# A change to a kernel

A Trainium2 kernel in raw Bass. Each change is traced through the code before it is run; then its result is given, and at the end why.

## The inputs

From the reference program:

~~~python
kernel_name = 'mk_xattn_ffn_d4_seqx_r4_c5ddf2'
~~~

The reference program's inputs, by name, type and shape:

~~~text
x: float32 [8, 256, 256]
ctx_768: float32 [8, 256, 192]
L0_xattn_Wv: float32 [128, 256]
L0_xattn_bv: float32 [128]
L0_xattn_Wt: float32 [128, 192]
L0_xattn_bt: float32 [128]
L0_ffn_shared_up: float32 [2, 128, 256]
L0_ffn_shared_down: float32 [2, 256, 128]
L0_ffn_routed_up: float32 [16, 128, 256]
L0_ffn_routed_down: float32 [16, 256, 128]
L0_ffn_router_w: float32 [16, 256]
L1_xattn_Wq: float32 [256, 1024]
L1_xattn_Wk: float32 [192, 1024]
L1_xattn_Wv: float32 [192, 1024]
L1_xattn_Wo: float32 [1024, 256]
L1_xattn_bo: float32 [256]
L1_ffn_w_gate: float32 [1024, 256]
L1_ffn_w_up: float32 [1024, 256]
L1_ffn_w_down: float32 [256, 1024]
L2_xattn_Wq: float32 [256, 512]
L2_xattn_Wk: float32 [192, 512]
L2_xattn_Wv: float32 [192, 512]
L2_xattn_Wo: float32 [512, 256]
L2_xattn_bo: float32 [256]
L2_ffn_Wv: float32 [256, 256]
L2_ffn_bv: float32 [256]
L2_ffn_Wg: float32 [8, 256]
L2_ffn_bg: float32 [8]
L2_ffn_Wp: float32 [8, 8, 256]
L2_ffn_alpha: float32 []
L2_ffn_g_r: float32 [8]
L2_ffn_b_r: float32 [8]
L2_ffn_g_c: float32 [8]
L2_ffn_b_c: float32 [8]
L2_ffn_W1: float32 [8, 32, 256]
L2_ffn_b1: float32 [8, 32]
L2_ffn_W2: float32 [8, 256, 32]
L2_ffn_b2: float32 [8, 256]
L3_xattn_W_d2v: float32 [256, 192]
L3_xattn_b_d2v: float32 [256]
L3_xattn_W_img: float32 [256, 256]
L3_xattn_b_img: float32 [256]
L3_xattn_W_txt: float32 [256, 256]
L3_xattn_b_txt: float32 [256]
L3_xattn_W_att0: float32 [128, 256]
L3_xattn_b_att0: float32 [128]
L3_xattn_W_att1: float32 [128, 256]
L3_xattn_b_att1: float32 [128]
L3_xattn_W_f1: float32 [1024, 512]
L3_xattn_b_f1: float32 [1024]
L3_xattn_W_f2: float32 [256, 1024]
L3_xattn_b_f2: float32 [256]
L3_ffn_Wr: float32 [256, 8]
L3_ffn_br: float32 [8]
L3_ffn_W1: float32 [8, 256, 1024]
L3_ffn_b1: float32 [8, 1024]
L3_ffn_W2: float32 [8, 1024, 256]
L3_ffn_b2: float32 [8, 256]
~~~

## The kernel

This version passes the check below. Parts that the changes do not touch are left out, as marked.

~~~python
import concourse.bass as bass
from concourse import mybir
from concourse.alu_op_type import AluOpType as ALU
from contextlib import ExitStack
F32 = mybir.dt.float32
BF16 = mybir.dt.bfloat16
F32R = mybir.dt.float32r
I32 = mybir.dt.int32
ACT = mybir.ActivationFunctionType
AX = mybir.AxisListType.X
ds = bass.ds
P = 128
D = 256
KD = D // P
DC = 192
B, S = 8, 256
T = B * S
NT = T // P
# ... lines 19 to 21 left out
HALF_C = DC - P
# ... lines 23 to 30 left out
class Order:
    def __init__(self, sem):
        self.sem, self.n, self.loop = sem, 0, None
# ... lines 34 to 39 left out
    def mark(self, ins):
        self.n += 1
        return ins.then_inc(self.sem, 1)
    def wait(self, eng):
        eng.wait_ge(self.sem, self.n if self.loop is None else self.loop[0] * self.loop[1] + self.n)
    def step(self, eng, ins):
        self.mark(ins)
        self.wait(eng)
# ... lines 48 to 53 left out
        outer, K.sem = K.sem, take
        emit(K)
        K.sem = outer
# ... lines 57 to 59 left out
def load_rows(eng, dst, src, sem):
    rows = src.shape[0]
    full = rows // P
    eng.dma_start(dst[:, 0:full, :], src[0:full * P, :].rearrange("(k p) n -> p k n", p=P)).then_inc(sem, 16)
    if rows % P:
        eng.dma_start(dst[0:rows % P, full, :], src[full * P:rows, :]).then_inc(sem, 16)
        return 32
    return 16
def start(K):
    nc, a = K.nc, K.a
    loaded, id0, zero_ok = K.sem("start_loaded"), K.sem("start_ident"), K.sem("start_zero")
    with nc.Block() as block:
        @block.sync
# ... lines 73 to 86 stand in the diff
            pool.memset(K.ones[:], 1.0)
            pool.memset(K.round[:], ROUND)
            pool.wait_ge(id0, 1)
            pool.affine_select(out=K.ident[:], in_=K.ident[:], compare_op=ALU.not_equal, fill=1.0, base=0,
                               pattern=[[-1, P]], channel_multiplier=1).then_inc(id0, 1)
            pool.wait_ge(id0, 2)
            pool.tensor_copy(K.identb[:], K.ident[:])
def finish(K):
    stored = K.sem("stored")
    with K.nc.Block() as block:
        @block.sync
        def _(sp):
            sp.dma_start(K.a["out"].rearrange("b (h p) d -> p (b h) d", p=P), K.X[:]).then_inc(stored, 16)
            sp.wait_ge(stored, 16)
def layernorm(K, name, load=None, quant=None, keep=None):
    nc, X, XT = K.nc, K.X, K.XT
    with ExitStack() as ctx:
        def sb(n, shape, dt=F32):
            return ctx.enter_context(nc.sbuf_tensor(f"{name}_{n}", shape, dt))
        G = TPC
# ... lines 107 to 121 left out
        with nc.Block() as block:
            if load:
                @block.sync
                def _(sp):
                    load(sp)
            if keep is not None:
                @block.gpsimd
                def _(pool):
                    with pool.Fori(0, NT // G) as g:
                        pool.wait_ge(xn_ready, G * (g + 1))
                        pool.tensor_copy(keep[:, ds(g * G, G), :], xn[:]).then_inc(kept, 1)
            @block.vector
            def _(dve):
                o = K.dve_order
                with dve.Fori(0, NT // G) as g:
                    for j in range(G):
                        dve.bn_stats(st[:, ds(g * G + j, 1), :], X[:, ds(g * G + j, 1), :]).then_inc(stats, 1)
# ... lines 139 to 149 left out
                with dve.Fori(0, NT // G) as g:
                    if quant:
# ... lines 152 to 161 left out
                        dve.tensor_scalar(xq[:], xr[:], ROUND, None, ALU.subtract).then_inc(q_ready, 1)
                        o.end(NT // G)
                    else:
                        for k in range(KD):
                            dve.wait_ge(t_done, KD * g + k + 1)
                            dve.tensor_copy(XT[:, k, ds(g * CH, CH)], K.bank[k][:]).then_inc(t_read, 1)
            @block.scalar
            def _(act):
# ... lines 170 to 172 left out
                with act.Fori(0, NT // G) as g:
# ... lines 174 to 176 left out
                    for j in range(G):
                        act.activation(xn[:, j, :], X[:, ds(g * G + j, 1), :], ACT.Identity,
                                       bias=nmr[:, ds(g * G + j, 1)], scale=rstd[:, ds(g * G + j, 1)]).then_inc(xn_ready, 1)
                    if quant:
                        for k in range(KD):
                            act.wait_ge(t_done, KD * g + k + 1)
                            act.activation(XQT[:, k, ds(g * CH, CH)], K.bank[k][:, 0:CH // 2].bitcast(BF16), ACT.Copy).then_inc(t_read, 1)
            @block.tensor
            def _(pe):
                src, ident = (xq, K.identb) if quant else (xn, K.ident)
# ... lines 187 to 198 left out
def l0_cosine(K):
    nc, a, X, XT, CT, bank = K.nc, K.a, K.X, K.XT, K.CT, K.bank
    HV = 128
    with ExitStack() as ctx:
        def sb(n, shape, dt=F32):
            return ctx.enter_context(nc.sbuf_tensor("l0x_" + n, shape, dt))
        wv, wt, bv, bt = sb("wv", [P, KD, HV]), sb("wt", [P, 2, HV]), sb("bv", [P, 1]), sb("bt", [P, 1])
        vT, tT, sq = sb("vT", [P, CH]), sb("tT", [P, CH]), sb("sq", [P, 2, CH])
        norm, rn, lim, cos = sb("norm", [P, 2 * TPC]), sb("rn", [P, 2 * TPC]), sb("lim", [P, TPC, S]), sb("cos", [P, TPC, S])
        loaded = K.sem("l0x_loaded")
        def load(sp):
            load_rows(sp, wv, a["L0_xattn_WvT"], loaded)
            load_rows(sp, wt, a["L0_xattn_WtT"], loaded)
            sp.dma_start(bv[:], a["L0_xattn_bv"].rearrange("(p a) -> p a", a=1)).then_inc(loaded, 16)
            sp.dma_start(bt[:], a["L0_xattn_bt"].rearrange("(p a) -> p a", a=1)).then_inc(loaded, 16)
            sp.wait_ge(loaded, 80)
# ... lines 215 to 244 left out
            def _(act):
                with act.Fori(0, NC) as c:
                    act.wait_ge(proj, c + 1)
                    act.wait_ge(dots, c)
                    act.activation(sq[:, 0, :], bank[0][:], ACT.Square, bias=bv[:]).then_inc(sides, 1)
                    act.activation(sq[:, 1, :], bank[1][:], ACT.Square, bias=bt[:]).then_inc(sides, 1)
                    act.activation(vT[:], bank[0][:], ACT.Identity, bias=bv[:]).then_inc(sides, 1)
                    act.activation(tT[:], bank[1][:], ACT.Identity, bias=bt[:]).then_inc(sides, 1)
                    act.wait_ge(norms, c + 1)
                    act.activation(norm[:], bank[2][:, 0:2 * TPC], ACT.Sqrt).then_inc(roots, 1)
# ... lines 255 to 287 left out
def router(K, name, E, k, w, bias, gates, mask, over_all, split=None):
    nc, XT, bank = K.nc, K.XT, K.bank
    with ExitStack() as ctx:
        def sb(n, shape, dt=F32):
            return ctx.enter_context(nc.sbuf_tensor(f"{name}_{n}", shape, dt))
# ... lines 293 to 297 left out
        logits, sh, xp, hi = (K.sem(f"{name}_{n}") for n in ("logits", "shifted", "exp", "hi"))
        with nc.Block() as block:
            @block.tensor
            def _(pe):
                for t in range(NT):
                    for kk in range(KD):
                        last = pe.matmul(bank[0][:, t * E:(t + 1) * E], XT[:, kk, t * P:(t + 1) * P], w[:, kk, :], start=kk == 0, stop=kk == 1)
                last.then_inc(logits, 1)
            @block.scalar
            def _(act):
                if split:
                    for kk in range(KD):
                        act.activation(split[0][:, kk, :], XT[:, kk, :], ACT.Copy).then_inc(hi, 1)
                act.wait_ge(sh, 1)
                act.activation(ex[:], ex[:], ACT.Exp).then_inc(xp, 1)
            if split:
                @block.gpsimd
                def _(pool):
                    for kk in range(KD):
                        pool.wait_ge(hi, kk + 1)
                        pool.tensor_tensor(split[1][:, kk, :], XT[:, kk, :], split[0][:, kk, :].bitcast(F32), ALU.subtract)
            @block.vector
            def _(dve):
# ... lines 321 to 324 left out
                raw = bank[0][:, 0:NT * E].rearrange("p (t e) -> p t e", e=E)
# ... lines 326 to 330 left out
                dve.tensor_tensor(ex[:], lg[:], mx[:].to_broadcast(every), ALU.subtract).then_inc(sh, 1)
# ... lines 332 to 346 left out
def small_experts(K, name, E, XH, XL, up, down, gates):
    nc, X, bank = K.nc, K.X, K.bank
    YB = bank[4:8]
    with ExitStack() as ctx:
        def sb(n, shape, dt=F32):
            return ctx.enter_context(nc.sbuf_tensor(f"{name}_{n}", shape, dt))
        wu, wd = [sb(f"wu{s}", [P, D]) for s in range(2)], [sb(f"wd{s}", [P, D]) for s in range(2)]
        wu_r = [[sb(f"wu{part}{s}", [P, D], F32R) for part in ("hi", "lo")] for s in range(2)]
        wd_r = [[sb(f"wd{part}{s}", [P, D], F32R) for part in ("hi", "lo")] for s in range(2)]
        h, h_hi, h_lo = sb("h", [P, 2, CH]), sb("hhi", [P, 2, CH], F32R), sb("hlo", [P, 2, CH], F32R)
        up_done, gelu_done, hi_done, lo_done, y_done, added, w_hi, w_ok = (
            K.sem(f"{name}_{n}") for n in ("updone", "gelu", "hi", "lo", "ydone", "added", "whi", "wok"))
        loaded = [K.sem(f"{name}_loaded{s}") for s in range(2)]
        def units(eng, body, lead=None):
# ... lines 361 to 372 left out
        with nc.Block() as block:
            @block.sync
            def _(sp):
                def load(e, s):
                    sp.dma_start(wu[s][:].rearrange("p (k n) -> p k n", k=KD), up[ds(e, 1), :, :].rearrange("e (k p) n -> p (e k) n", p=P)).then_inc(loaded[s], 16)
                    sp.dma_start(wd[s][:], down[ds(e, 1), :, :].rearrange("e p n -> p (e n)")).then_inc(loaded[s], 16)
                for s in range(2):
                    load(s, s)
                with sp.Fori(0, E // 2 - 1) as pair:
                    for s in range(2):
                        sp.wait_ge(w_ok, 2 * (pair * 2 + s + 1))
                        load(pair * 2 + 2 + s, s)
            @block.gpsimd
            def _(pool):
                pool.sem_inc(y_done, 2)
                def split(pair, s):
                    e = pair * 2 + s
                    pool.wait_ge(loaded[s], 32 * (pair + 1))
                    if not isinstance(pair, int) or pair > 0:
                        pool.wait_ge(y_done, NC * (e - 1) + 2)
                    pool.tensor_tensor(wu_r[s][0][:], wu[s][:], K.zero[:], ALU.add).then_inc(w_hi, 1)
                    pool.tensor_tensor(wd_r[s][0][:], wd[s][:], K.zero[:], ALU.add).then_inc(w_hi, 1)
                    pool.wait_ge(w_hi, 2 * (e + 1))
                    pool.tensor_tensor(wu_r[s][1][:], wu[s][:], wu_r[s][0][:].bitcast(F32), ALU.subtract).then_inc(w_ok, 1)
                    pool.tensor_tensor(wd_r[s][1][:], wd[s][:], wd_r[s][0][:].bitcast(F32), ALU.subtract).then_inc(w_ok, 1)
# ... lines 398 to 403 left out
            def _(pe):
                def hidden(pair, s, c, n):
# ... lines 406 to 408 left out
                    terms = [(w, x, k) for w, x in ((0, XH), (1, XH), (0, XL)) for k in range(KD)]
# ... lines 410 to 413 left out
                def outputs(pair, s, c, n):
# ... lines 415 to 417 left out
                    for j in range(TPC):
                        y = YB[c % 2 * 2 + j // 2][:, j % 2 * D:(j % 2 + 1) * D]
                        w = slice(j * P, (j + 1) * P)
# ... lines 421 to 426 left out
            def _(act):
                act.sem_inc(gelu_done, 2)
                def body(pair, s, c, n):
# ... lines 430 to 434 left out
                    act.activation(h_hi[:, c % 2, :], h[:, c % 2, :], ACT.Copy).then_inc(hi_done, 1)
                units(act, body)
            @block.vector
            def _(dve):
                dve.sem_inc(added, 2 * TPC)
                dve.sem_inc(lo_done, 2)
                def rest(pair, s, c, n):
                    dve.wait_ge(hi_done, n + 1)
                    dve.wait_ge(y_done, n + 1)
                    dve.tensor_tensor(h_lo[:, c % 2, :], h[:, c % 2, :], h_hi[:, c % 2, :].bitcast(F32), ALU.subtract).then_inc(lo_done, 1)
# ... lines 445 to 453 left out
def l0_ffn(K):
    nc, a = K.nc, K.a
    E, NS = 16, 2
    with ExitStack() as ctx:
        w = ctx.enter_context(nc.sbuf_tensor("l0f_wr", [P, KD, E], F32))
        gates = ctx.enter_context(nc.sbuf_tensor("l0f_gates", [P, NT, NS + E], F32))
        XH, XL = (ctx.enter_context(nc.sbuf_tensor("l0f_" + n, [P, KD, T], F32R)) for n in ("xh", "xl"))
        loaded = K.sem("l0f_loaded")
        def load(sp):
            load_rows(sp, w, a["L0_ffn_router_wT"], loaded)
            sp.wait_ge(loaded, 16)
        layernorm(K, "ln0f", load)
        with nc.Block() as block:
            @block.gpsimd
            def _(pool):
                pool.memset(gates[:, :, 0:NS], 1.0)
# ... lines 470 to 475 stand in the diff
    HP, G, QT = H // 2, H // 8, S // P
    Q = HP + 2 * G
    R = 2 * G + 1
    sc, tp, ob, pj = bank[0:2], bank[2:4], bank[4:6], bank[6:8]
# ... lines 480 to 503 stand in the diff
        o_read = [K.sem(f"{name}_oread{q}") for q in range(QT)]
        rs_done, zeroed = K.sem(name + "_rsdone"), K.sem(name + "_zeroed")
        EC, RC = 2, G - 1
        def schedule(eng, qkp, vp, main, drain, tail, order=None, per_trip=0):
            qkp(0)
            vp(0)
            with eng.Fori(0, B - 1) as b:
                if order:
                    order.begin(b, per_trip)
                main(b), qkp(b + 1), drain(b), vp(b + 1), tail(b)
                if order:
                    order.end(B - 1)
            main(B - 1), drain(B - 1), tail(B - 1)
        def nothing(b):
            pass
# ... lines 519 to 549 stand in the diff
                    pe.wait_ge(exp_done, 2 * n)
                    for q in range(QT):
                        last = pe.matmul(sc[h % 2][:, q * S:(q + 1) * S], qk[:, h // 2, (h % 2) * S + q * P:(h % 2) * S + (q + 1) * P],
                                         qk[:, h // 2, 2 * S:3 * S], start=True, stop=True)
                    last.then_inc(s_done, 1)
                def turn(b, h):
                    n = b * H + h
                    pe.wait_ge(exp_done, 2 * (n + 1) + EC)
                    pe.wait_ge(pt_ready, n)
                    for kt in range(2):
                        for q in range(QT):
                            c = (kt * QT + q) * P
                            last = pe.transpose(tp[h % 2][:, c:c + P], pr[:, h % 2, q, kt * P:(kt + 1) * P], K.ident[:])
                    last.then_inc(t_done, 1)
                def values(b, h):
                    n = b * H + h
                    g = h // 8
                    pe.wait_ge(pt_ready, n + 2)
                    if h == 0:
                        pe.wait_ge(pj_read, (b + 1) * Q + 1)
                    for q in range(QT):
                        if h % 8 == 0:
                            pe.wait_ge(o_read[q], b * R + g)
                        for kt in range(2):
                            c = (kt * QT + q) * P
                            last = pe.matmul(ob[q][:, (h % 8) * DH:(h % 8 + 1) * DH], pt[:, h % 2, c:c + P],
                                             v[:, kt, h * DH:(h + 1) * DH], start=kt == 0, stop=kt == 1)
                    last.then_inc(pv_done, 1)
                def main(b):
                    for h in range(H):
# ... lines 580 to 582 left out
                        if h >= 2:
                            values(b, h - 2)
                def drain(b):
                    turn(b, H - 1)
                    values(b, H - 2)
                    values(b, H - 1)
                def tail(b):
                    for g in range(G):
                        for q in range(QT):
                            pe.wait_ge(o_read[q], b * R + G + g)
                            for i in range(4):
                                last = pe.transpose(ob[q][:, i * P:(i + 1) * P], o[:, q, (g * 4 + i) * P:(g * 4 + i + 1) * P], K.ident[:])
# ... lines 595 to 604 stand in the diff
                act.sem_inc(pj_read, 1)
                act.sem_inc(exp_done, EC)
                def copy_qk(b):
                    act.wait_ge(s_done, H * b)
                    for p in range(HP):
                        act.wait_ge(pj_done, b * Q + p + 1)
                        for i in range(2):
                            r = slice(i * DH, (i + 1) * DH)
                            act.activation(qk[r, p, i * S:(i + 1) * S], pj[p % 2][r, 0:S], ACT.Copy, scale=DH ** -0.5)
                        act.activation(qk[:, p, 2 * S:3 * S], pj[p % 2][:, S:2 * S], ACT.Copy).then_inc(pj_read, 1)
                def copy_v(b):
                    act.wait_ge(pv_done, H * b + 1)
                    for u in range(2 * G):
                        n = HP + u
                        act.wait_ge(pj_done, b * Q + n + 1)
                        act.activation(v[:, u % 2, (u // 2) * CH:(u // 2 + 1) * CH], pj[n % 2][:], ACT.Copy).then_inc(pj_read, 1)
                def main(b):
                    for h in range(H):
                        n = b * H + h
                        act.wait_ge(max_done, n + 1)
                        act.wait_ge(t_done, n)
                        if h % 8 == 0:
                            act.wait_ge(rs_done, b * G + h // 8)
# ... lines 628 to 639 stand in the diff
                dve.sem_inc(pt_ready, 1)
                dve.sem_inc(t_done, 1)
                dve.sem_inc(pv_done, 1)
                if RC:
                    dve.sem_inc(rs_done, RC)
                def maximum(b, h):
                    n = b * H + h
                    dve.wait_ge(s_done, n + 1)
                    dve.wait_ge(exp_done, 2 * n)
                    dve.tensor_reduce(nmax[:, h % 2, :], sc[h % 2][:].rearrange("p (q s) -> p q s", q=QT), AX, ALU.max,
                                      negate=True).then_inc(max_done, 1)
                def copy_turned(b, h):
                    n = b * H + h
# ... lines 653 to 655 left out
                def normalise(b, g):
                    dve.wait_ge(pv_done, b * H + 8 * (g + 1) + 1)
                    dve.wait_ge(o_read[QT - 1], b * R + g)
                    dve.reciprocal(rsum[:], sums[:, :, g * 8:(g + 1) * 8]).then_inc(rs_done, 1)
                    dve.wait_ge(rs_done, b * G + g + 1 + RC)
                    for q in range(QT):
                        dve.tensor_tensor(o[:, q, g * CH:(g + 1) * CH].rearrange("p (h d) -> p h d", d=DH),
                                          ob[q][:].rearrange("p (h d) -> p h d", d=DH),
                                          rsum[:, q, :].unsqueeze(2).to_broadcast([P, 8, DH]), ALU.mult).then_inc(o_read[q], 1)
                def main(b):
                    for h in range(H):
                        maximum(b, h)
                        if h >= 1:
                            copy_turned(b, h - 1)
                        if h >= 2 and (h - 2) % 8 == 7:
                            normalise(b, (h - 2) // 8)
                def drain(b):
                    copy_turned(b, H - 1)
                    normalise(b, G - 1)
# ... lines 675 to 682 stand in the diff
                    for q in range(QT):
                        dve.wait_ge(o_read[q], (b + 1) * R)
                        xt = X[:, ds(b * QT + q, 1), :]
                        dve.tensor_tensor(xt, xt, tmp[:, q:q + 1, :], ALU.add)
                schedule(dve, nothing, nothing, main, drain, tail)
def l1_xattn(K):
    a = K.a
    cross_attention(K, "l1x", 16, a["L1_xattn_Wq"], a["L1_xattn_Wk"], a["L1_xattn_Wv"], a["L1_xattn_Wo"], a["L1_xattn_bo"])
def l2_xattn(K):
    a = K.a
    cross_attention(K, "l2x", 8, a["L2_xattn_Wq"], a["L2_xattn_Wk"], a["L2_xattn_Wv"], a["L2_xattn_Wo"], a["L2_xattn_bo"])
def ternary(K, name, weights, ones_bank=None):
    nc = K.nc
    with ExitStack() as ctx:
        n_w = len(weights)
        asum = ctx.enter_context(nc.sbuf_tensor(name + "_asum", [P, n_w], F32))
        thr = ctx.enter_context(nc.sbuf_tensor(name + "_thr", [P, 2, n_w], F32))
        below = [ctx.enter_context(nc.sbuf_tensor(f"{name}_below{i}", list(w.shape), BF16)) for i, (w, _, _, _) in enumerate(weights)]
        summed, total, ready = K.sem(name + "_summed"), K.sem(name + "_total"), K.sem(name + "_thr")
        loaded = [K.sem(f"{name}_loaded{i}") for i in range(n_w)]
        with nc.Block() as block:
            @block.sync
            def _(sp):
                for i, (w, src, _, _) in enumerate(weights):
                    load_rows(sp, w, src, loaded[i])
            @block.vector
            def _(dve):
                o = K.dve_order
                o.step(dve, dve.memset(asum[:], 0.0))
                for i, (w, src, _, _) in enumerate(weights):
                    rows = src.shape[0]
                    dve.wait_ge(loaded[i], 16 * (1 + (rows % P > 0)))
# ... lines 715 to 723 left out
                for i, (w, src, _, scale) in enumerate(weights):
                    count = src.shape[0] * src.shape[1]
                    o.mark(dve.tensor_scalar(scale, K.bank[0][:, i:i + 1], 1.0 / count, 1e-5, ALU.mult, ALU.max))
                o.wait(dve)
                for i, (_, _, _, scale) in enumerate(weights):
# ... lines 729 to 731 left out
                for i, (w, src, q, _) in enumerate(weights):
                    for r, ks in row_parts(src.shape[0]):
                        o.mark(dve.tensor_scalar(below[i][r, ks, :], w[r, ks, :], thr[r, 1, i:i + 1], None, ALU.is_lt))
                o.wait(dve)
                for i, (w, src, q, _) in enumerate(weights):
# ... lines 737 to 741 left out
            def _(pe):
                pe.wait_ge(summed, 1)
                pe.matmul(K.bank[0][:, 0:n_w], K.ones[:], asum[:], start=True, stop=True).then_inc(total, 1)
def row_parts(rows):
    full = rows // P
    parts = [(slice(0, P), slice(0, full))]
    return parts + ([(slice(0, rows % P), slice(full, full + 1))] if rows % P else [])
@stage
def l1_ffn(K):
# ... lines 751 to 753 left out
    with ExitStack() as ctx:
        def sb(n, shape, dt=F32):
            return ctx.enter_context(nc.sbuf_tensor("l1f_" + n, shape, dt))
# ... lines 757 to 772 left out
        with nc.Block() as block:
# ... lines 774 to 802 left out
            def _(act):
                act.wait_ge(scl_ok, 2)
                def gate(t):
# ... lines 806 to 808 left out
                    act.activation(g[:, CH:N], gb[1][:], ACT.Silu, scale=sg[:, ds(t, 1)]).then_inc(gate_ok, 1)
# ... lines 810 to 812 left out
                def copy_turned(t):
                    act.wait_ge(turned, t + 1)
                    act.wait_ge(y_done, t)
                    act.activation(hT[:].rearrange("p i n -> p (i n)"), tb[:].bitcast(BF16), ACT.Copy).then_inc(hT_ok, 1)
# ... lines 817 to 824 left out
            def _(dve):
# ... lines 826 to 829 left out
                def hidden(t):
                    dve.wait_ge(up_done, t + 1)
                    dve.wait_ge(gate_ok, t + 1)
                    for half in range(2):
                        c = slice(half * CH, (half + 1) * CH)
                        ins = dve.scalar_tensor_tensor(h[:, c], ub[half][:], su[:, ds(t, 1)], g[:, c], ALU.mult, ALU.mult)
                    ins.then_inc(h_ok, 1)
# ... lines 837 to 844 left out
                def quantised(t):
                    dve.wait_ge(rounded, t + 1)
                    dve.wait_ge(turned, t)
                    dve.tensor_scalar(hq[:], h[:], ROUND, None, ALU.subtract).then_inc(q_ok, 1)
# ... lines 849 to 863 left out
def l2_ffn(K):
    nc, a, X, XT, bank = K.nc, K.a, K.X, K.XT, K.bank
# ... lines 866 to 869 left out
    with ExitStack() as ctx:
        def sb(n, shape, dt=F32):
            return ctx.enter_context(nc.sbuf_tensor("l2f_" + n, shape, dt))
        wv, w1, w2 = sb("wv", [P, KD, D]), sb("w1", [P, KD, N1]), sb("w2", [P, KD, D])
# ... lines 874 to 881 left out
        loaded = K.sem("l2f_loaded")
        def load(sp):
            n = load_rows(sp, wv, a["L2_ffn_WvT"], loaded) + load_rows(sp, w1, a["L2_ffn_W1cat"], loaded)
            n += load_rows(sp, w2, a["L2_ffn_W2cat"], loaded)
            small = [(bv[:], a["L2_ffn_bv"]), (b1[:, 0:E + NH], a["L2_ffn_b1cat"].partition_broadcast(P)), (b2[:], a["L2_ffn_b2"]),
                     (alpha[:], a["L2_ffn_alpha"].partition_broadcast(P)),
                     (gb[:].rearrange("p a b e -> p (a b e)"), a["L2_ffn_gb"].partition_broadcast(P))]
            for dst, src in small:
                sp.dma_start(dst, src).then_inc(loaded, 16)
            sp.wait_ge(loaded, n + 16 * len(small))
# ... lines 892 to 895 left out
        with nc.Block() as block:
# ... lines 897 to 928 left out
            def _(act):
                act.wait_ge(al, 1)
                act.activation(alpha[:], alpha[:], ACT.Sigmoid).then_inc(sg, 1)
                with act.Fori(0, NC) as c:
# ... lines 933 to 944 left out
                    act.activation(weT[:], bank[0][0:E, :], ACT.Copy).then_inc(t_ok, 1)
                    act.activation(hT[:, 0, :], bank[6][:], ACT.Copy).then_inc(t_ok, 1)
            @block.vector
            def _(dve):
# ... lines 949 to 954 left out
                with dve.Fori(0, NC) as c:
# ... lines 956 to 980 left out
                    dve.tensor_tensor(ex[:], vals[:, :, 0:E], top[:, :, 0:1].to_broadcast([P, TPC, E]), ALU.subtract).then_inc(sh, 1)
# ... lines 982 to 996 left out
def global_quant(K, name, items):
# ... lines 998 to 1000 left out
    with ExitStack() as ctx:
        def sb(n, shape, dt=F32):
            return ctx.enter_context(nc.sbuf_tensor(f"{name}_{n}", shape, dt))
# ... lines 1004 to 1006 left out
        with nc.Block() as block:
            @block.vector
            def _(dve):
# ... lines 1010 to 1018 left out
                for i, (parts, _) in enumerate(items):
                    dve.tensor_reduce(item_max[:, i:i + 1], part_max[:, n:n + len(parts)], AX, ALU.max).then_inc(maxed, 1)
# ... lines 1021 to 1036 left out
            def _(pe):
                pe.wait_ge(maxed, n_i)
                pe.transpose(K.bank[0][0:n_i, 0:P], item_max[:], K.ident[:]).then_inc(turned, 1)
                pe.wait_ge(topped, 1)
                pe.matmul(K.bank[1][:, 0:n_i], top[:].to_broadcast([n_i, P]), K.ident[0:n_i, 0:n_i], start=True, stop=True).then_inc(spread, 1)
            @block.scalar
            def _(act):
                act.wait_ge(inv_ok, n_i)
                for i, (parts, _) in enumerate(items):
                    for x, q in parts:
                        p = x.shape[0]
                        act.activation(x, x, ACT.Identity, bias=K.round[0:p, :], scale=inv[0:p, i:i + 1]).then_inc(scaled, 1)
def bit_linear(K, name, jobs, relu=False):
    nc = K.nc
    units = [(j, m) for j, job in enumerate(jobs) for m in range(job[3].shape[1])]
    R = min(4, len(units))
# ... lines 1053 to 1058 left out
            def _(dve):
                for j, job in enumerate(jobs):
                    dve.tensor_tensor(scale[:, j:j + 1], job[4], job[5], ALU.mult).then_inc(scale_ok, 1)
# ... lines 1062 to 1073 left out
            def _(act):
                act.sem_inc(read, R)
                act.wait_ge(scale_ok, len(jobs))
                with act.Fori(0, NC) as c:
                    for u, (j, m) in enumerate(units):
                        out, bias = jobs[j][3], jobs[j][6]
                        act.wait_ge(done, c * len(units) + u + 1)
                        act.activation(out[:, m, ds(c * CH, CH)], K.bank[u % R][:], ACT.Relu if relu else ACT.Identity,
                                       bias=bias[:, m:m + 1], scale=scale[:, j:j + 1]).then_inc(read, 1)
def shared_key_attention(K, name, F, kv):
    nc, bank = K.nc, K.bank
    NB, QT, A = 2, S // P, len(kv)
    with ExitStack() as ctx:
        def sb(n, shape, dt=F32):
            return ctx.enter_context(nc.sbuf_tensor(f"{name}_{n}", shape, dt))
        fs, kb, kt = sb("fs", [P, NB, S]), sb("kb", [P, NB, S]), sb("kt", [P, NB, 2, P])
        nmax, sums, rs = sb("nmax", [P, NB * QT]), sb("sums", [P, NB * QT]), sb("rs", [P, NB * QT])
        pr, pt = sb("pr", [P, NB, QT, S]), sb("pt", [P, NB, 2 * S])
        kb_ok, fs_ok, s_done, kt_ok, max_ok, exp_ok, pr_ok, t_done, pt_ok, y_done, added = (
            K.sem(f"{name}_{x}") for x in ("kb", "fs", "sdone", "kt", "max", "exp", "pr", "tdone", "pt", "ydone", "added"))
        with nc.Block() as block:
            @block.gpsimd
            def _(pool):
                with pool.Fori(0, B // NB) as g:
                    for i in range(A):
                        n = g * A + i
                        pool.wait_ge(t_done, n)
                        pool.tensor_copy(kb[:].rearrange("p b s -> p (b s)"), kv[i][:, ds(g * NB * S, NB * S)]).then_inc(kb_ok, 1)
# ... lines 1102 to 1133 left out
            def _(act):
                with act.Fori(0, B // NB) as g:
                    for i in range(A):
# ... lines 1137 to 1146 left out
                        act.activation(kt[:].rearrange("p b k s -> p (b k s)"), bank[2][:], ACT.Copy).then_inc(kt_ok, 1)
            @block.vector
            def _(dve):
                o = K.dve_order
                with dve.Fori(0, B // NB) as g:
                    o.begin(g, A * NB * 3)
                    for i in range(A):
# ... lines 1154 to 1162 left out
                        for b in range(NB):
                            dve.wait_ge(exp_ok, QT * (NB * n + b + 1))
                            w = slice(b * QT, (b + 1) * QT)
                            o.step(dve, dve.reciprocal(rs[:, w], sums[:, w]))
                            for q in range(QT):
                                x = b * QT + q
                                ins = dve.tensor_scalar(pr[:, b, q, :], pr[:, b, q, :], rs[:, x:x + 1], 0.1, ALU.mult, ALU.mult)
                                if q == 0:
                                    o.mark(ins)
                            ins.then_inc(pr_ok, 1)
# ... lines 1173 to 1179 left out
                        dve.tensor_tensor(fb, fb, bank[5][:].unsqueeze(1).to_broadcast([P, KD, NB * S]), ALU.add).then_inc(added, 1)
                    o.end(B // NB)
@stage
def l3_xattn(K):
    nc, a, X, XT, CT, bank = K.nc, K.a, K.X, K.XT, K.CT, K.bank
    N = 1024
    KN = N // P
    with ExitStack() as ctx:
        def sb(n, shape, dt=F32, c=ctx):
            return c.enter_context(nc.sbuf_tensor("l3x_" + n, shape, dt))
        ws = [("d2v", DC, D), ("img", D, D), ("txt", D, D), ("att0", D, P), ("att1", D, P), ("f1", 2 * D, N), ("f2", N, D)]
        q, scale, bias = {}, sb("wscale", [P, len(ws)]), {}
        for n, rows, cols in ws:
# ... lines 1193 to 1195 left out
        loaded = K.sem("l3x_loaded")
        with ExitStack() as wctx:
            ternary(K, "l3t", [(sb("w_" + n, [P, -(-rows // P), cols], F32, wctx), a[f"L3_xattn_W_{n}T"], q[n], wsc[n]) for n, rows, cols in ws])
        def load(sp):
            for n, rows, cols in ws:
                src = a[f"L3_xattn_b_{n}"]
                sp.dma_start(bias[n][:], src.partition_broadcast(P) if n == "f2" else src).then_inc(loaded, 16)
            sp.wait_ge(loaded, 16 * len(ws))
# ... lines 1204 to 1222 left out
                def _(dve):
                    for k in range(KD):
                        K.dve_order.step(dve, dve.tensor_reduce(avg[:, k, :], IMG[:, k, :].rearrange("p (b s) -> p b s", s=S), AX, ALU.add))
                    dve.tensor_scalar(avg[:], avg[:], 1.0 / S, None, ALU.mult)
# ... lines 1227 to 1235 left out
                def _(dve):
                    for k in range(KD):
                        dve.tensor_copy(qa[:, 2 + k, :].rearrange("p (b s) -> p b s", s=S), avg_q[:, k, :].unsqueeze(2).to_broadcast([P, B, S]))
            bit_linear(K, "l3l3", [(qa, q["f1"], 2 * D, hid, s[:, 4:5], wsc["f1"], bias["f1"])], relu=True)
        qh, out_scale = sb("qh", [P, KN, T], BF16, hctx), sb("oscale", [P, 1], F32, hctx)
        tmp = sb("tmp", [P, 2, D], F32, hctx)
# ... lines 1242 to 1245 left out
            def _(pe):
                with pe.Fori(0, NT // 2) as g:
                    for i in range(2):
                        pe.wait_ge(y_read, 2 * g + i + 1)
                        for k in range(KN):
                            last = pe.matmul(bank[i][:, 0:D], qh[:, k, ds((g * 2 + i) * P, P)], q["f2"][:, k, :], start=k == 0, stop=k == KN - 1)
                        last.then_inc(y_done, 1)
# ... lines 1253 to 1268 left out
def place_tokens(K, name, mask, gates, slot, gate, tile_expert):
# ... lines 1270 to 1272 left out
    with ExitStack() as ctx:
        def sb(n, shape, dt=F32):
            return ctx.enter_context(nc.sbuf_tensor(f"{name}_{n}", shape, dt))
        before, ones, chosen = sb("before", [P, P], BF16), sb("ones", [P, P], BF16), sb("chosen", [P, NT, E], BF16)
# ... lines 1277 to 1282 left out
            def _(pool):
                pool.memset(ones[:], 1.0).then_inc(tri, 1)
                pool.wait_ge(tri, 1)
                pool.affine_select(out=before[:], in_=ones[:], compare_op=ALU.is_gt, fill=0.0, base=0,
                                   pattern=[[1, P]], channel_multiplier=-1).then_inc(tri, 1)
# ... lines 1288 to 1328 left out
def routed_tiles(K, name, E, N, wu, wd, b1, b2_src, tile_expert, weights, weights_n):
# ... lines 1330 to 1334 left out
    def part(at, n, k):
# ... lines 1336 to 1343 left out
    G = SLOT_TILES // U
    def tiles(eng, body):
# ... lines 1346 to 1353 left out
        at = tile_expert[:, i:i + 1] if isinstance(i, int) else tile_expert[:, ds(i, 1)]
        return eng.value_load(at, min_val=0, max_val=E - 1)
    with nc.Block() as block:
        @block.sync
        def _(sp):
            sp.dma_start(b2.rearrange("p e d -> p (e d)"), b2_src.partition_broadcast(P)).then_inc(b2_in, 16)
            def load(i, u):
                sp.dma_start(xs[:, u, :], K.slots[ds(i * P, P), :]).then_inc(x_in[u], 16)
# ... lines 1362 to 1468 left out
def l3_ffn(K):
# ... lines 1470 to 1472 left out
    with ExitStack() as ctx:
        def sb(n, shape, dt=F32):
            return ctx.enter_context(nc.sbuf_tensor("l3f_" + n, shape, dt))
# ... lines 1476 to 1480 left out
        loaded, weights, scattered = K.sem("l3f_loaded"), K.sem("l3f_weights"), K.sem("l3f_scattered")
        gathered = [K.sem(f"l3f_gathered{i}") for i in range(NT)]
        XN = K.CT[:].rearrange("p k t -> p (k t)").rearrange("p (t d) -> p t d", d=D)
        def load(sp):
            load_rows(sp, w, a["L3_ffn_Wr"], loaded)
            sp.dma_start(br[:], a["L3_ffn_br"].partition_broadcast(P)).then_inc(loaded, 16)
            sp.dma_start(b1[:], a["L3_ffn_b1p"].rearrange("p e m -> p (e m)")).then_inc(loaded, 16)
            for e in range(E):
                sp.dma_start(wu[:, e * KD:(e + 1) * KD, :], a["L3_ffn_W1"][e].rearrange("(k p) n -> p k n", p=P)).then_inc(weights, 16)
                sp.dma_start(wd[:, e * HT:(e + 1) * HT, :], a["L3_ffn_W2"][e].rearrange("(k p) n -> p k n", p=P)).then_inc(weights, 16)
            sp.wait_ge(loaded, 48)
# ... lines 1492 to 1498 left out
            def _(pool):
                pool.wait_ge(K.slots_zeroed, 16)
                for t in range(NT):
                    for i in range(TOP3):
                        pool.indirect_dma_start(K.slots, bass.IndirectOffsetOnAxis(ap=slot[i][:, t:t + 1], axis=0),
                                                XN[:, t, :], None).then_inc(scattered, 16)
                pool.wait_ge(scattered, 16 * NT * TOP3)
# ... lines 1506 to 1510 left out
            def _(pool):
                for t in range(NT):
                    for i in range(TOP3):
                        pool.indirect_dma_start(YS[i][:, t, :], None, K.slot_out,
                                                bass.IndirectOffsetOnAxis(ap=slot[i][:, t:t + 1], axis=0)).then_inc(gathered[t], 16)
            @block.vector
            def _(dve):
                for t in range(NT):
                    dve.wait_ge(gathered[t], 16 * TOP3)
                    for i in range(TOP3):
                        dve.scalar_tensor_tensor(X[:, t, :], YS[i][:, t, :], gate[i][:, t:t + 1], X[:, t, :], ALU.mult, ALU.add).then_inc(first, 1)
                        dve.wait_ge(first, TOP3 * t + i + 1)
def build(nc, a, first=0, last=7):
    with ExitStack() as ctx:
        K = Shared()
        K.nc, K.a = nc, a
        K.sem = lambda n: ctx.enter_context(nc.semaphore(n))
        def sb(n, shape, dt=F32):
            return ctx.enter_context(nc.sbuf_tensor(n, shape, dt))
        K.X, K.XT, K.CT = sb("X", [P, NT, D]), sb("XT", [P, KD, T]), sb("CT", [P, 2, T])
        K.ident, K.identb, K.ones = sb("ident", [P, P]), sb("identb", [P, P], BF16), sb("ones", [P, P])
        K.zero, K.slots_zeroed = sb("zero", [P, D]), K.sem("slots_zeroed")
        K.slots, K.slot_out = (nc.dram_tensor(n, (SLOT_TILES * P, D), F32, kind="Internal").ap() for n in ("slots", "slot_out"))
        K.round, K.carry = sb("round", [P, 1]), sb("carry", [P, 1])
        K.bank = [ctx.enter_context(nc.psum_tensor(f"bank{i}", [P, CH], F32)) for i in range(8)]
        K.dve_order, K.act_order, K.pool_order = (Order(K.sem(n)) for n in ("dve_order", "act_order", "pool_order"))
# ... lines 1537 to 1581 left out
    data = arrays(inputs)
# ... lines 1583 to 1587 left out
~~~

## The check

Each version is built for the chip and then run in the instruction-level simulator with its race detector on. The run must end, and the outputs must be finite and agree with the reference within bounds. A version can fail by a data race, a semaphore race, a deadlock, NaN or inf, wrong values, a read of memory that it has not written, or a refusal by the build. The simulator fills memory that was never written with NaN and refuses most reads of bytes that still belong to an earlier tile. The race detector takes semaphore waits and drains, with what follows from them, as order. Queue order serves between TensorE's matmuls and transposes, except in the row-tile case below; on another engine it does not order a compute instruction's write after an earlier compute instruction's read, whatever the distance. It also counts as data races, when nothing orders them, two engines on one PSUM bank and 32-partition quadrant, reads included; two matmuls from different row tiles of one tiling mode into one bank and quadrant; and two Pool instructions in which different Q7 cores both read or both write the same 16 partitions, the cores being counted from each operand's start partition. A wait on an engine's compute instruction covers its earlier compute instructions. Most reads of SBUF or PSUM bytes last written under another tensor's name are refused, padding included.

## Change 1, to the kernel above

~~~diff
--- before.py
+++ after.py
@@ -73,14 +73,14 @@
         def _(sp):
             sp.dma_start(K.X[:], a["x"].rearrange("b (h p) d -> p (b h) d", p=P)).then_inc(loaded, 16)
             n = 16 + load_rows(sp, K.CT, a["ctxT"], loaded)
-            sp.wait_ge(loaded, n)
+            sp.dma_start(K.CT[HALF_C:P, 1, :], a["ctxT"][P:DC, :]).then_inc(loaded, 16)
+            sp.wait_ge(loaded, n + 16)
             sp.wait_ge(zero_ok, 1)
             sp.dma_start(K.slots.rearrange("(i p) d -> p i d", p=P),
                          K.zero[:].unsqueeze(1).to_broadcast([P, SLOT_TILES, D])).then_inc(K.slots_zeroed, 16)
         @block.vector
         def _(dve):
             dve.memset(K.zero[:], 0.0).then_inc(zero_ok, 1)
-            dve.memset(K.CT[HALF_C:P, 1, :], 0.0)
         @block.gpsimd
         def _(pool):
             pool.memset(K.ident[:], 0.0).then_inc(id0, 1)
@@ -470,6 +470,32 @@
         router(K, "l0r", E, 4, w, None, gates[:, :, NS:NS + E], None, True, split=(XH, XL))
         small_experts(K, "l0e", NS + E, XH, XL, a["L0_ffn_upT"], a["L0_ffn_downT"],
                       lambda t, e: gates[:, t, ds(e, 1)])
+def split_weights(K, name, weights):
+    nc = K.nc
+    hi_ok, lo_ok = K.sem(name + "_hi"), K.sem(name + "_lo")
+    tiles = [(w[:, k, :], hi[:, k, :], lo[:, k, :], stacked and k == 1)
+             for w, (hi, lo), stacked in weights for k in range(w.shape[1])]
+    with nc.Block() as block:
+        @block.scalar
+        def _(act):
+            for w, hi, _, _ in tiles:
+                act.activation(hi, w, ACT.Copy).then_inc(hi_ok, 1)
+            act.wait_ge(lo_ok, len(tiles))
+            for w, _, lo, stacked in tiles:
+                if stacked:
+                    for c in range(0, lo.shape[1], D):
+                        act.activation(lo[HALF_C:P, c:c + D], K.zero[HALF_C:P, :], ACT.Copy)
+        def rests(eng, share):
+            for n in range(share, len(tiles), 2):
+                w, hi, lo, _ = tiles[n]
+                eng.wait_ge(hi_ok, n + 1)
+                eng.tensor_tensor(lo, w, hi.bitcast(F32), ALU.subtract).then_inc(lo_ok, 1)
+        @block.vector
+        def _(dve):
+            rests(dve, 0)
+        @block.gpsimd
+        def _(pool):
+            rests(pool, 1)
 def cross_attention(K, name, H, wq_d, wk_d, wv_d, wo_d, bo_d):
     nc, a, X, XT, CT, bank = K.nc, K.a, K.X, K.XT, K.CT, K.bank
     DH = 64
@@ -480,24 +506,35 @@
     with ExitStack() as ctx:
         def sb(n, shape, dt=F32):
             return ctx.enter_context(nc.sbuf_tensor(f"{name}_{n}", shape, dt))
-        wq, wk, wv = sb("wq", [P, KD, H * DH]), sb("wk", [P, 2, H * DH]), sb("wv", [P, 2, H * DH])
-        wo, bo = sb("wo", [P, HP, D]), sb("bo", [P, D])
-        ctb = sb("ctb", [P, 2, S])
+        HD = H * DH
+        wq, wk, wv, wo = ([sb(n + part, [P, kt, cols], F32R) for part in ("hi", "lo")]
+                          for n, kt, cols in (("wq", KD, HD), ("wk", 2, HD), ("wv", 2, HD), ("wo", HP, D)))
+        bo = sb("bo", [P, D])
+        loaded = K.sem(name + "_loaded")
+        with ExitStack() as wctx:
+            raw = [wctx.enter_context(nc.sbuf_tensor(f"{name}_{n}", list(w[0].shape), F32)) for n, w in (("wq", wq), ("wk", wk), ("wv", wv), ("wo", wo))]
+            def load(sp):
+                n = 0
+                for w, src in zip(raw, (wq_d, wk_d, wv_d, wo_d)):
+                    n += load_rows(sp, w, src, loaded)
+                    if src.shape[0] == DC:
+                        sp.dma_start(w[HALF_C:P, 1, :], src[P:DC, :]).then_inc(loaded, 16)
+                        n += 16
+                sp.dma_start(bo[:], bo_d.rearrange("(a n) -> a n", a=1).partition_broadcast(P)).then_inc(loaded, 16)
+                sp.wait_ge(loaded, n + 16)
+            layernorm(K, name + "_ln", load)
+            split_weights(K, name + "_split", list(zip(raw, (wq, wk, wv, wo), (False, True, True, False))))
+        xhi, xlo, chi, clo = (sb(n, [P, kt, S], F32R) for n, kt in (("xhi", KD), ("xlo", KD), ("chi", 2), ("clo", 1)))
         qk = sb("qk", [P, HP, 3 * S])
         v = sb("v", [P, 2, H * DH])
         nmax = sb("nmax", [P, 2, QT])
         pr = sb("pr", [P, 2, QT, S])
         pt = sb("pt", [P, 2, 2 * S])
         sums, rsum = sb("sums", [P, QT, H]), sb("rsum", [P, QT, 8])
-        o, oT, tmp = sb("o", [P, QT, H * DH]), sb("oT", [P, QT, HP, P]), sb("tmp", [P, QT, D])
-        loaded = K.sem(name + "_loaded")
-        def load(sp):
-            n = load_rows(sp, wq, wq_d, loaded) + load_rows(sp, wk, wk_d, loaded) + load_rows(sp, wv, wv_d, loaded)
-            n += load_rows(sp, wo, wo_d, loaded)
-            sp.dma_start(bo[:], bo_d.rearrange("(a n) -> a n", a=1).partition_broadcast(P)).then_inc(loaded, 16)
-            sp.wait_ge(loaded, n + 16)
-        layernorm(K, name + "_ln", load)
-        ctb_ready, pj_done, pj_read = (K.sem(f"{name}_{x}") for x in ("ctb", "pjdone", "pjread"))
+        o, tmp = sb("o", [P, QT, H * DH]), sb("tmp", [P, QT, D])
+        oT = [sb("oT" + part, [P, QT, HP, P], F32R) for part in ("hi", "lo")]
+        in_hi, in_ready, oT_hi = (K.sem(f"{name}_{x}") for x in ("inhi", "inready", "othi"))
+        pj_done, pj_read = (K.sem(f"{name}_{x}") for x in ("pjdone", "pjread"))
         s_done, max_done, exp_done, t_done, pt_ready, pv_done = (
             K.sem(f"{name}_{x}") for x in ("sdone", "maxdone", "expdone", "tdone", "ptready", "pvdone"))
         o_ready = [K.sem(f"{name}_oready{q}") for q in range(QT)]
@@ -519,31 +556,43 @@
         with nc.Block() as block:
             @block.gpsimd
             def _(pool):
-                def copy_context(b):
+                def parts(b):
+                    x, c = XT[:, :, ds(b * S, S)], CT[:, :, ds(b * S, S)]
                     pool.wait_ge(pj_done, Q * b)
-                    pool.tensor_copy(ctb[:], CT[:, :, ds(b * S, S)]).then_inc(ctb_ready, 1)
+                    pool.tensor_copy(xhi[:], x).then_inc(in_hi, 1)
+                    pool.tensor_copy(chi[:], c).then_inc(in_hi, 1)
+                    pool.wait_ge(in_hi, 2 * (b + 1))
+                    pool.tensor_tensor(xlo[:], x, xhi[:].bitcast(F32), ALU.subtract).then_inc(in_ready, 1)
+                    pool.tensor_tensor(clo[:], c[:, 0:1, :], chi[:, 0:1, :].bitcast(F32), ALU.subtract).then_inc(in_ready, 1)
+                    pool.wait_ge(in_ready, 3 * b + 2)
+                    pool.tensor_tensor(chi[HALF_C:P, 1, :], c[HALF_C:P, 1, :], chi[HALF_C:P, 1, :].bitcast(F32), ALU.subtract).then_inc(in_ready, 1)
                 with pool.Fori(0, B) as b:
-                    copy_context(b)
+                    parts(b)
             @block.tensor
             def _(pe):
                 def qk_products(b):
-                    pe.wait_ge(ctb_ready, b + 1)
+                    pe.wait_ge(in_ready, 3 * (b + 1))
                     for p in range(HP):
                         pe.wait_ge(pj_read, b * Q + p)
                         t, w = pj[p % 2], slice(p * P, (p + 1) * P)
-                        for k in range(KD):
-                            pe.matmul(t[:, 0:S], wq[:, k, w], XT[:, k, ds(b * S, S)], start=k == 0, stop=k == KD - 1)
-                        pe.matmul(t[:, S:2 * S], wk[:, 0, w], ctb[:, 0, :], start=True, stop=False)
-                        pe.matmul(t[:, S:2 * S], wk[:, 1, w], ctb[:, 1, :], start=False, stop=True).then_inc(pj_done, 1)
+                        terms = [(wq[i][:, k, w], x[:, k, :]) for i, x in ((0, xhi), (0, xlo), (1, xhi)) for k in range(KD)]
+                        for i, (wt, x) in enumerate(terms):
+                            pe.matmul(t[:, 0:S], wt, x, start=i == 0, stop=i == len(terms) - 1)
+                        terms = [(0, 0, chi[:, 0, :]), (0, 0, clo[:, 0, :]), (1, 0, chi[:, 0, :]), (0, 1, chi[:, 1, :]), (1, 1, chi[:, 1, :])]
+                        for i, (part, k, c) in enumerate(terms):
+                            last = pe.matmul(t[:, S:2 * S], wk[part][:, k, w], c, start=i == 0, stop=i == len(terms) - 1)
+                        last.then_inc(pj_done, 1)
                 def v_products(b):
                     for u in range(2 * G):
                         kt, g = u % 2, u // 2
                         n = HP + u
                         pe.wait_ge(pj_read, b * Q + n)
                         t, w = pj[n % 2], slice(g * CH, (g + 1) * CH)
-                        pe.matmul(t[:], ctb[:, 0, kt * P:(kt + 1) * P], wv[:, 0, w], start=True, stop=False)
-                        pe.matmul(t[:], ctb[:, 1, kt * P:(kt + 1) * P], wv[:, 1, w], start=False,
-                                  stop=True).then_inc(pj_done, 1)
+                        keys = slice(kt * P, (kt + 1) * P)
+                        terms = [(0, 0, chi[:, 0, keys]), (0, 0, clo[:, 0, keys]), (1, 0, chi[:, 0, keys]), (0, 1, chi[:, 1, keys]), (1, 1, chi[:, 1, keys])]
+                        for i, (part, k, c) in enumerate(terms):
+                            last = pe.matmul(t[:], c, wv[part][:, k, w], start=i == 0, stop=i == len(terms) - 1)
+                        last.then_inc(pj_done, 1)
                 def scores(b, h):
                     n = b * H + h
                     pe.wait_ge(pj_read, b * Q + h // 2 + 2)
@@ -595,10 +644,11 @@
                             last.then_inc(o_ready[q], 1)
                     for q in range(QT):
                         pe.wait_ge(o_read[q], b * R + 2 * G)
-                        for p in range(HP):
-                            last = pe.matmul(ob[q][:, 0:D], oT[:, q, p, :], wo[:, p, :], start=p == 0, stop=p == HP - 1)
+                        terms = [(x, w, p) for p in range(HP) for x, w in ((0, 0), (0, 1), (1, 0))]
+                        for i, (x, w, p) in enumerate(terms):
+                            last = pe.matmul(ob[q][:, 0:D], oT[x][:, q, p, :], wo[w][:, p, :], start=i == 0, stop=i == len(terms) - 1)
                         last.then_inc(o_ready[q], 1)
-                pe.wait_ge(zeroed, 4)
+                pe.wait_ge(zeroed, 2)
                 schedule(pe, qk_products, v_products, main, drain, tail)
             @block.scalar
             def _(act):
@@ -628,12 +678,15 @@
                         for q in range(QT):
                             act.activation(pr[:, h % 2, q, :], sc[h % 2][:, q * S:(q + 1) * S], ACT.Exp, bias=nmax[:, h % 2, q:q + 1],
                                            accum_out=sums[:, q, h:h + 1]).then_inc(exp_done, 1)
-                schedule(act, copy_qk, copy_v, main, nothing, nothing)
+                def tail(b):
+                    for g in range(G):
+                        for q in range(QT):
+                            act.wait_ge(o_ready[q], b * (G + 1) + g + 1)
+                            act.activation(oT[0][:, q, g * 4:(g + 1) * 4, :], ob[q][:].rearrange("p (i n) -> p i n", i=4), ACT.Copy).then_inc(oT_hi, 1)
+                schedule(act, copy_qk, copy_v, main, nothing, tail)
             @block.vector
             def _(dve):
                 order = K.dve_order
-                dve.memset(wk[HALF_C:P, 1, :], 0.0).then_inc(zeroed, 1)
-                dve.memset(wv[HALF_C:P, 1, :], 0.0).then_inc(zeroed, 1)
                 for i in range(2):
                     other = slice((1 - i) * DH, (2 - i) * DH)
                     dve.memset(qk[other, :, i * S:(i + 1) * S], 0.0).then_inc(zeroed, 1)
@@ -675,8 +728,10 @@
                 def tail(b):
                     for g in range(G):
                         for q in range(QT):
-                            dve.wait_ge(o_ready[q], b * (G + 1) + g + 1)
-                            dve.tensor_copy(oT[:, q, g * 4:(g + 1) * 4, :], ob[q][:].rearrange("p (i n) -> p i n", i=4)).then_inc(o_read[q], 1)
+                            dve.wait_ge(oT_hi, b * G * QT + g * QT + q + 1)
+                            w = slice(g * 4, (g + 1) * 4)
+                            dve.tensor_tensor(oT[1][:, q, w, :], ob[q][:].rearrange("p (i n) -> p i n", i=4), oT[0][:, q, w, :].bitcast(F32),
+                                              ALU.subtract).then_inc(o_read[q], 1)
                     for q in range(QT):
                         dve.wait_ge(o_ready[q], b * (G + 1) + G + 1)
                         dve.tensor_tensor(tmp[:, q, :], ob[q][:, 0:D], bo[:], ALU.add).then_inc(o_read[q], 1)
~~~

### Trace

1. The hunks, in order.
 - `start`: a third DMA fills `K.CT[64:128, 1, :]` from `ctxT[128:192]`; the wait becomes `n + 16`; the zero memset of those bytes goes.
 - `split_weights` is new: semaphores `_hi`, `_lo`; scalar writes hi, vector and gpsimd write lo, scalar zeroes some lo rows.
 - `cross_attention` buffers: F32R hi/lo pairs for four weights, raw copies in `wctx`, plus `xhi`, `xlo`, `chi`, `clo`, `oT` pair; semaphores `in_hi`, `in_ready`, `oT_hi`.
 - Pool `parts`, the PE product term lists, `zeroed` 4 to 2, a scalar `tail`, and a vector tail that subtracts.

2. `start`. Increments on `loaded`: X 16, `load_rows` of 192 rows 32, the new DMA 16, total 64. `n` is 48, so the wait is 64. `load_rows` writes k=0 and partitions 0..63 of k=1; the new DMA writes partitions 64..127 of k=1, shape [64, 2048] on both sides. There is no overlap, and every CT byte is written.

3. Who else relied on zeros in CT? `l0_cosine` loads `wt` by `load_rows`, which leaves `wt[64:128,1,:]` unwritten; the lines that fill it or slice around it are left out. Reading it unfilled would already have failed, so it is filled or avoided; the fill value cannot be seen. In l3, `global_quant` uses `p = x.shape[0]`, which allows partial parts, and a maximum of magnitudes is unchanged by duplicates. The printed lines show no failure here.

4. Weight loads for l1x: wq 16, wk 32+16, wv 32+16, wo 16, so `n` = 128; `bo` adds 16; the wait is 144. wo has 1024 rows, not 192, so it gets no third DMA. All raw bytes are written, under the raw names, before the layernorm block ends.

5. `split_weights`, H=16: tiles 2+2+2+8 = 14. Scalar posts `hi_ok` 1..14 in order; vector takes n=0,2,..,12 and waits 1,3,..,13; gpsimd takes 1,..,13 and waits 2,..,14. With H=8 there are 12 tiles. Can scalar's `wait_ge(lo_ok, 14)` be met by the wrong increments of two engines? Exactly 14 exist, so both engines must have finished. The zeroing of `lo[64:128, c:c+256]` for wk and wv at k=1 is then ordered after their subtractions. `K.zero` is [P,256] and was written in `start`; operands start at partition 64 on both sides. `activation(..., ACT.Copy)` into F32R has the router's `split[0]` as a like use.

6. Space, H=16. Shared: X, XT, CT 49,152 plus about 2,320 for the small ones. l1x: weight pairs 65,536; bo 1,024; input parts 7,168; qk 24,576; v 8,192; pr and pt 8,192; o 8,192; tmp 2,048; oT 16,384; small 208. This comes to about 193,000 bytes, or 188.5 KiB, against the roughly 208 KiB usable that the Trainium skill's SBUF page gives. During `wctx` there are 32 KiB of raw instead of the working set, which is less. Space holds among the visible tensors.

7. Reuse of raw's bytes by `xhi`, `qk` and others: are they written under the new names first? `xhi`, `xlo`, `clo` are written whole and `chi` whole by the copy. qk's halves come from the two memsets and `copy_qk`. `oT` at g=0,1 covers p 0..7, which is HP=8 (g=0 and HP=4 for l2x). No unwritten read.

8. Pool `parts`, trip 0: wait `pj_done` 0; copies raise `in_hi` to 2; wait 2; `xlo` and `clo` raise `in_ready` to 2; wait 2; the in-place subtract makes 3. Trip 3: waits 4-fold, `in_hi` 8, `in_ready` 11, ends at 12. Trip 7 ends at 24. PE waits `3*(b+1)`: 3, 12, 24. Only Pool increments these.

9. The subtract starts at partition 64, so by the check's counting cores 0..3 serve 64..127, while the full `chi` copy uses cores 4..7 there. Can they race? In the same trip the copy is complete at `in_hi >= 2*(b+1)`, and `xlo`/`clo` at `3*b+2`. The next trip's copy waits `pj_done >= Q*(b+1)`, and PE raised that only after `in_ready >= 3*(b+1)`. The Q7-core warning of the Trainium skill's GPSIMD page (completion needs a semaphore) is met on both sides.

10. That same `pj_done` wait also protects `xhi`, `chi` and `clo` from being overwritten while PE reads them: Q = 8+4 = 12 increments per trip, and `v_products(b)` is the last reader. In reverse, `qk_products(b+1)` needs Pool trip b+1, which needs only trip b's products, already issued before `main(b)`. No cycle.

11. Arithmetic. wk hi at k=1 holds the tail rows twice; `chi[:,1]` holds hi then remainder; lo at k=1 is zero in 64..127. Terms (0,1) and (1,1) give whi·chi + whi·clo + wlo·chi. With k=0's three terms that is the full split, lacking only lo·lo. Pool `tensor_copy` into F32R is a form not printed elsewhere: `small_experts` adds `K.zero` instead. Does the copy round? The Trainium skill does not say for this engine copy. If it merely kept bits, the remainder would be zero and precision would suffer; the declared F32R output makes a converting write the natural reading. This stays a residual risk.

12. PE groups: `t[:,0:S]` completes six terms before `t[:,S:2S]` starts with its own `start`; clearing bits leaves the first data intact. Output widths of 256 and 512 fit one bank.

13. Tail, G=2, QT=2. PE transposes g=0 into ob[0], ob[1] and raises `o_ready[q]` to 1; scalar waits `b*3+g+1`, reads ob[q], writes `oT[0]`; `oT_hi` runs 1,2,3,4 in g,q order. Vector waits `b*4+g*2+q+1`, so scalar's read of the bank is over before vector's. Vector then raises `o_read[q]`; PE needs `b*5+2+g` before reusing the bank, and `b*5+4` before the output matmuls. At b=7 the last values are `oT_hi` 32 and `o_read` 39. The vector operands are one PSUM and one SBUF input.

14. Overwriting `oT[0]` in trip b+1: scalar waits `o_ready[0] >= (b+1)*3+1`, posted by a later PE instruction than all of trip b's output matmuls; PE had also waited for both `o_read[q]`. That covers PE's and vector's reads. `oT[1]` follows through `oT_hi`. `o` is protected the same way.

15. Does scalar's new tail block anything? Its order is main, copy_qk, copy_v, tail. `copy_v(b+1)` needs PE's drain and `v_products(b+1)`, which precede PE's tail; PE's tail needs only scalar and vector tails. No cycle forms, including after the last trip. `zeroed` has two remaining increments and PE waits 2.

16. Nothing traced fails. The riskiest new access is the partition-64 in-place subtract on `chi`, closed by `pool.wait_ge(in_ready, 3 * b + 2)` and the `pj_done` wait; the remaining doubt is Pool's rounding copy, which would show as wrong values. The forecast is a pass.

Verdict before the run: it passes the check (chance of passing: 77 in 100).

### Result

The version passed the check.

## Why change 1 passed

A near version failed with a data race:

~~~text
RaceCondition: Serialization hazard (Pool instruction with Q7 core 4 reading SBUF partitions 64-79 then Pool instruction with Q7 core 0 reading SBUF partitions 64-79): the earlier instruction is Pool instruction #97 and engine Pool is only synchronized with Pool instructions through #95 when the current instruction issues; two Q7 cores both reading, or both writing, the same 16 SBUF partitions at the same time can corrupt data and hang the Pool engine (seen on trn2 hardware). Make the Pool engine wait for the earlier instruction's completion before it issues the current one.
Earlier instruction:
[cut]
~~~

From that version to this one (the hunks that bear on the fault; one other is left out):

~~~diff
--- before.py
+++ after.py
@@ -571,4 +565,5 @@
                     pool.tensor_tensor(xlo[:], x, xhi[:].bitcast(F32), ALU.subtract).then_inc(in_ready, 1)
                     pool.tensor_tensor(clo[:], c[:, 0:1, :], chi[:, 0:1, :].bitcast(F32), ALU.subtract).then_inc(in_ready, 1)
+                    pool.wait_ge(in_ready, 3 * b + 2)
                     pool.tensor_tensor(chi[HALF_C:P, 1, :], c[HALF_C:P, 1, :], chi[HALF_C:P, 1, :].bitcast(F32), ALU.subtract).then_inc(in_ready, 1)
                 with pool.Fori(0, B) as b:
~~~

The easiest place to break is Pool's `parts`. The `xlo` and `clo` subtracts read their operands from partition 0, so core 4 serves partitions 64-79. The last subtract takes `c[HALF_C:P, 1, :]` and `chi[HALF_C:P, 1, :]`, which start at partition 64, so core 0 reads those same 16 partitions. The message states the deciding rule: two Q7 cores both reading, or both writing, one group of 16 needs Pool to wait for the earlier completion. The GPSIMD page agrees that consecutive Pool instructions are no barrier between cores.

The near version lacked `pool.wait_ge(in_ready, 3 * b + 2)`. Its Pool was synchronized only through #95, while #97 read partitions 64-79 with core 4. The message does not name the lines; #97 is likely the `clo` subtract, and #95 the `chi` copy that `pool.wait_ge(in_hi, 2 * (b + 1))` covers. The added wait is met only when both earlier subtracts of the trip have finished, and only Pool raises `in_ready`.

Across trips, `pool.wait_ge(pj_done, Q * b)` keeps the partition-64 subtract ahead of the next copies, because PE's products first wait for `in_ready` at `3 * (b + 1)`.

The trace in hindsight. The forecast was right. Step 9 decided it: it counted cores 0..3 against 4..7 and closed the overlap with `3*b+2`, and step 16 named that access as the riskiest.

Step 5 is false in "With H=8 there are 12 tiles": `wo` then has 4 blocks, so 2+2+2+4 = 10. The wait uses `len(tiles)`, so nothing changes. Step 13 is false in "the last values are `oT_hi` 32 and `o_read` 39": 39 is PE's last wait, and the bias add brings `o_read[q]` to 40. Step 15 is false in "PE's tail needs only scalar and vector tails": at g=0 it waits for `o_read[q]` at `b * R + G`, which `normalise` in vector's drain brings about; that needs only PE's own drain, which comes before its tail, so there is still no cycle.

Step 3 rested on left-out lines for `wt` and `global_quant`; step 11 guessed that Pool's copy into F32R rounds. The pass shows both were good enough for the check in the simulator; it settles nothing about the chip.

To carry over. When a Pool instruction's operands start at another partition than its predecessors', map each operand's 16-partition groups to cores from its own start. Check for a completion wait or a drain behind every earlier Pool instruction in which a different core reads the groups that this one reads, or writes those that it writes, reads against reads included.
